# Reordered GpSimd and TensorE units, whole-tile ReLU with separate pooling, and split load semaphores in the two-layer interaction kernel

A Trainium2 kernel in raw Bass, reviewed for correctness before it was run.

## The reference

~~~python
import numpy as np
import jax
import jax.numpy as jnp
def _softmax(x, axis=-1):
    return jax.nn.softmax(x, axis=axis)
def _gelu(x):
    return jax.nn.gelu(x, approximate=True)
def _silu(x):
    return jax.nn.silu(x)
def _sigmoid(x):
    return jax.nn.sigmoid(x)
def _layernorm(x, axis=-1, eps=1e-05):
    m = jnp.mean(x, axis=axis, keepdims=True)
    v = jnp.var(x, axis=axis, keepdims=True)
    return (x - m) / jnp.sqrt(v + eps)
def _scatter_add(tgt, idx, src, axis=0):
    return tgt.at[idx].add(src)
def _segment_sum(src, seg, n):
    return jax.ops.segment_sum(src, seg, n)
kernel_name = 'mk_rec_standalone_d1_rec_r8_d2d4fa'
def setup_inputs(seed: int=0):
    np.random.seed(seed)
    _w = jnp.asarray
    def _rec_inputs():
        import jax
        import jax.numpy as jnp
        _rk = jax.random.key(seed)
        r_x = -0.000292821 + 1.00034 * jax.random.normal(jax.random.fold_in(_rk, 1), (512, 64, 64), jnp.float32)
        return r_x
    r_x = _rec_inputs()
    def _L0_rec_setup():
        import jax, jax.numpy as jnp
        import numpy as np
        B, F, D = (1024, 64, 64)
        key = jax.random.key(seed)
        ks = jax.random.split(key, 7)
        return {'x': jax.random.normal(ks[0], (B, F, D), dtype=jnp.float32), 'W1': jax.random.normal(ks[1], (F, F * F), dtype=jnp.float32) * 0.02, 'b1': jax.random.normal(ks[2], (F,), dtype=jnp.float32) * 0.02, 'W2': jax.random.normal(ks[3], (F, F * F), dtype=jnp.float32) * 0.02, 'b2': jax.random.normal(ks[4], (F,), dtype=jnp.float32) * 0.02, 'Wfc': jax.random.normal(ks[5], (1, 2 * F), dtype=jnp.float32) * 0.02, 'bfc': jax.random.normal(ks[6], (1,), dtype=jnp.float32) * 0.02}
    _L0_rec_all = _L0_rec_setup()
    _L0_rec_in = {k: v for k, v in _L0_rec_all.items() if k in ('W1', 'b1', 'W2', 'b2', 'Wfc', 'bfc')}
    del _L0_rec_all
    return {'r_x': r_x, 'L0_rec_W1': _L0_rec_in['W1'], 'L0_rec_b1': _L0_rec_in['b1'], 'L0_rec_W2': _L0_rec_in['W2'], 'L0_rec_b2': _L0_rec_in['b2'], 'L0_rec_Wfc': _L0_rec_in['Wfc'], 'L0_rec_bfc': _L0_rec_in['bfc']}
def reference(r_x, L0_rec_W1, L0_rec_b1, L0_rec_W2, L0_rec_b2, L0_rec_Wfc, L0_rec_bfc):
    import jax
    import jax.numpy as jnp
    def _L0_rec_ref(x, W1, b1, W2, b2, Wfc, bfc):
        import jax, jax.numpy as jnp
        import numpy as np
        B, F, D = (1024, 64, 64)
        b_, f0, d = x.shape
        x0 = x[:, :, None, :]
        h = x
        xs = []
        for W, b in ((W1, b1), (W2, b2)):
            z = (x0 * h[:, None, :, :]).reshape(b_, f0 * f0, d)
            h = jax.nn.relu(jnp.einsum('oc,bcd->bod', W, z) + b[None, :, None])
            xs.append(h)
        pooled = jnp.sum(jnp.concatenate(xs, axis=1), axis=2)
        return pooled @ Wfc.T + bfc
    y = _L0_rec_ref(r_x, L0_rec_W1, L0_rec_b1, L0_rec_W2, L0_rec_b2, L0_rec_Wfc, L0_rec_bfc)
    return y
_drawn_inputs = setup_inputs
def setup_inputs(seed=0):
    import zlib
    import numpy as np
    out = dict(_drawn_inputs(seed))
    spreads = {}
    factors = {'L0_rec_b2': 4.598}
    for name, (base, spread) in spreads.items():
        noise = np.random.default_rng([zlib.crc32(name.encode()), seed]).standard_normal(out[name].shape)
        drawn = base * np.exp(spread * noise) if base else spread * noise
        out[name] = jnp.asarray(drawn.astype(out[name].dtype))
    for name, factor in factors.items():
        out[name] = (out[name] * factor).astype(out[name].dtype)
    return out
~~~

## The kernel before

This version passed the check below.

~~~python
from contextlib import ExitStack
import numpy as np
import concourse.bass as bass
from concourse import mybir
ALU = mybir.AluOpType
ACT = mybir.ActivationFunctionType
F32 = mybir.dt.float32
P = 128
FEAT = 64
EMB = 64
BATCH = 512
TILE_B = 8
T = TILE_B * EMB
HALVES = 2
PAIRS = BATCH // (TILE_B * HALVES)
BLK = 4
NBLK = FEAT // BLK
MATCH = NBLK - 1
MAIN = MATCH * (NBLK // 2 - 1)
SPARE = MATCH * (NBLK // 2)
NSPARE = P - SPARE
SLOTS = 2 * BLK
DIAG = FEAT + FEAT // 2
C1 = BLK * BLK
C2 = SLOTS * BLK
KS = NBLK // 2 - 1
ORDER = [MATCH] + 2 * list(range(MATCH))
ORDER = ORDER[:1 + MATCH + 2 * KS]
XROWS = len(ORDER) * BLK
HROWS = (1 + MATCH + KS) * BLK
DVE_B = 3
V_RING = 3
G_RING = 2
DMA = 16
def partition_features():
    feats = np.zeros((P, SLOTS), np.int64)
    hblk = np.zeros(P, np.int64)
    four = np.arange(BLK)
    for n in range(MATCH):
        for k in range(1, KS + 1):
            p = n * KS + k - 1
            feats[p] = np.concatenate([(n + 2 * k) % MATCH * BLK + four, n * BLK + four])
            hblk[p] = (n + k) % MATCH
        feats[MAIN + n] = np.concatenate([MATCH * BLK + four, n * BLK + four])
        hblk[MAIN + n] = n
    for s in range(NSPARE):
        one, two = ORDER[s] * BLK, ORDER[s + NSPARE] * BLK
        feats[SPARE + s] = [one, one + 1, two, two + 1, one + 2, one + 3, two + 2, two + 3]
        hblk[SPARE + s] = MATCH
    return feats, hblk
def feature_order():
    return np.array([ORDER[r // BLK] * BLK + r % BLK for r in range(FEAT)])
def build(nc, x, w1, w1t, w2, bias, wfc, bfc, out):
    with ExitStack() as ctx:
        def sb(name, shape):
            return ctx.enter_context(nc.sbuf_tensor(name, shape, F32))
        def sem(name):
            return ctx.enter_context(nc.semaphore(name))
        xs = sb("xs", [P, 2, HALVES, SLOTS, T])
        hrep = sb("hrep", [P, HALVES, BLK, T])
        diag0 = sb("diag0", [DIAG, HALVES, T])
        diag1 = sb("diag1", [DIAG, HALVES, T])
        zv = sb("zv", [P, V_RING, HALVES, BLK, T])
        zg = sb("zg", [P, G_RING, HALVES, BLK, T])
        zd = sb("zd", [DIAG, HALVES, T])
        w1s = sb("w1s", [P, C1 + 1, FEAT])
        w2s = sb("w2s", [P, C2, FEAT])
        bias_s = sb("bias_s", [P, 2])
        wfc_s = sb("wfc_s", [P, 2, HALVES])
        bfc_s = sb("bfc_s", [HALVES, 1])
        h1 = sb("h1", [P, T])
        h2 = sb("h2", [P, T])
        pooled = sb("pooled", [P, 2, PAIRS, TILE_B])
        out_s = sb("out_s", [HALVES, PAIRS * TILE_B])
        w1t_s = zg[:, 0, 0].rearrange("p b t -> p (b t)")[:, 0:(C1 + 1) * FEAT].rearrange(
            "p (c o) -> p c o", o=FEAT)
        operand = [[ctx.enter_context(nc.psum_tensor(f"operand{b}{h}", [P, T], F32))
                    for h in range(HALVES)] for b in range(DVE_B)]
        acc1 = ctx.enter_context(nc.psum_tensor("acc1", [P, T], F32))
        acc2 = ctx.enter_context(nc.psum_tensor("acc2", [P, T], F32))
        h_dram = nc.dram_tensor("h_scratch", [2, HALVES * HROWS, T], F32, kind="Internal").ap()
        weights_loaded = sem("weights_loaded")
        w1_summed = sem("w1_summed")
        xa_loaded = [sem(f"xa_loaded{i}") for i in range(2)]
        xb_loaded = [sem(f"xb_loaded{i}") for i in range(2)]
        diag_loaded = sem("diag_loaded")
        operand_ready = sem("operand_ready")
        zv_ready = sem("zv_ready")
        zg_ready = sem("zg_ready")
        zd_ready = sem("zd_ready")
        zv_used = sem("zv_used")
        zg_used = sem("zg_used")
        zd_used = sem("zd_used")
        acc2_copied = sem("acc2_copied")
        h1_ready = sem("h1_ready")
        h2_ready = sem("h2_ready")
        h1_stored = sem("h1_stored")
        h_loaded = sem("h_loaded")
        final_ready = sem("final_ready")
        out_ready = sem("out_ready")
        out_stored = sem("out_stored")
        X_DMAS, DIAG_DMAS, STORE_DMAS, H_DMAS, W_DMAS = 5, 4, 4, 4, 6
        def v_units(phase, b):
            return phase * DVE_B + (b + 1)
        def halves(phase, b, h):
            return phase * (DVE_B * HALVES) + (b * HALVES + h + 1)
        def steps(eng, step):
            step(0, 0, 1)
            with eng.Fori(0, PAIRS // 2 - 2) as j:
                step(j * 2 + 1, 1, j + 2)
                step(j * 2 + 2, 0, j + 2)
            for s in range(PAIRS - 3, PAIRS):
                step(s, s % 2, (s + 1) // 2 + 1)
        def is_last(s):
            return isinstance(s, int) and s == PAIRS - 1
        def last_phase(s):
            return s * 3 + (2 if is_last(s) else 3)
        block = ctx.enter_context(nc.Block())
        @block.sync
        def _(sp):
            def rows(tensor, index, row, dims, run=BLK):
                whole = tensor[index]
                return bass.AP(tensor=whole.tensor, offset=whole.offset + row * T,
                               ap=[[step * T, n] for step, n in dims] + [[1, run * T]])
            def load_x(g, parity, part):
                loaded = (xa_loaded, xb_loaded)[part][parity]
                dst = xs[:, parity, :, part * BLK:(part + 1) * BLK, :]
                k_step = 2 * BLK if part == 0 else 0
                for h in range(HALVES):
                    sp.dma_start(dst[0:MAIN, h].rearrange("p a t -> p (a t)"),
                                 rows(x, g, h * XROWS + BLK + k_step,
                                      [[BLK, MATCH], [k_step, KS]])).then_inc(loaded, DMA)
                    two = BLK // 2
                    sp.dma_start(dst[SPARE:P, h].rearrange("p (v f) t -> p v (f t)", v=2),
                                 rows(x, g, h * XROWS + part * two,
                                      [[BLK, NSPARE], [NSPARE * BLK, 2]], two)
                                 ).then_inc(loaded, DMA)
                row, step = (0, 0) if part == 0 else (BLK, BLK)
                sp.dma_start(dst[MAIN:SPARE].rearrange("p h a t -> p h (a t)"),
                             rows(x, g, row, [[step, MATCH], [XROWS, HALVES]])
                             ).then_inc(loaded, DMA)
            def load_diag(g):
                xg = x[g]
                for dst, odd in ((diag0, 0), (diag1, 1)):
                    sp.dma_start(dst[0:FEAT], xg[:, 0:FEAT, :].rearrange("h r t -> r h t")
                                 ).then_inc(diag_loaded, DMA)
                    sp.dma_start(dst[FEAT:DIAG], xg[:, odd:FEAT:2, :].rearrange("h r t -> r h t")
                                 ).then_inc(diag_loaded, DMA)
            def spread_h1(g, parity):
                sp.wait_ge(h1_ready, g + 1)
                for h in range(HALVES):
                    sp.dma_start(h_dram[parity, h * HROWS:h * HROWS + FEAT, :], h1[h * FEAT:(h + 1) * FEAT, :]
                                 ).then_inc(h1_stored, DMA)
                    sp.dma_start(h_dram[parity, h * HROWS + FEAT:(h + 1) * HROWS, :],
                                 h1[h * FEAT + BLK:h * FEAT + BLK + KS * BLK, :]
                                 ).then_inc(h1_stored, DMA)
            def load_h(g, parity, stored):
                sp.wait_ge(h1_stored, stored)
                dst = hrep[:, :, :, :].rearrange("p h b t -> p h (b t)")
                for h in range(HALVES):
                    sp.dma_start(dst[0:MAIN, h], rows(h_dram, parity, h * HROWS + 2 * BLK,
                                                      [[BLK, MATCH], [BLK, KS]])
                                 ).then_inc(h_loaded, DMA)
                sp.dma_start(dst[MAIN:SPARE], rows(h_dram, parity, BLK,
                                                   [[BLK, MATCH], [HROWS, HALVES]])
                             ).then_inc(h_loaded, DMA)
                sp.dma_start(dst[SPARE:P], rows(h_dram, parity, 0, [[0, NSPARE], [HROWS, HALVES]])
                             ).then_inc(h_loaded, DMA)
            sp.dma_start(w1s[:, :, :], w1).then_inc(weights_loaded, DMA)
            sp.dma_start(w1t_s, w1t).then_inc(weights_loaded, DMA)
            load_x(0, 0, 1)
            load_x(0, 0, 0)
            load_diag(0)
            sp.dma_start(w2s[:, :, :], w2).then_inc(weights_loaded, DMA)
            sp.dma_start(bias_s[:, :], bias).then_inc(weights_loaded, DMA)
            sp.dma_start(wfc_s[:, :, :], wfc).then_inc(weights_loaded, DMA)
            sp.dma_start(bfc_s[:, :], bfc).then_inc(weights_loaded, DMA)
            load_x(1, 1, 1)
            load_x(1, 1, 0)
            sp.wait_ge(zd_ready, 1)
            load_diag(1)
            spread_h1(0, 0)
            load_h(0, 0, STORE_DMAS * DMA)
            def value(v):
                if not isinstance(v, int):
                    sp.compute_val(v)
                return v
            def step(s, parity, nth):
                if is_last(s):
                    return
                phase_done = value(halves(s * 3 + 1, DVE_B - 1, 1))
                g_phase_done = value(s * 6 + 4)
                phases_done = value(halves(s * 3 + 3, DVE_B - 1, 1))
                g_phases_done = value(s * 6 + 8)
                stored = value((s + 2) * (STORE_DMAS * DMA))
                more = not (isinstance(s, int) and s + 2 >= PAIRS)
                if more:
                    sp.wait_ge(zd_ready, s + 2)
                    load_diag(s + 2)
                    sp.wait_ge(zv_ready, phase_done)
                    sp.wait_ge(zg_ready, g_phase_done)
                    load_x(s + 2, parity, 0)
                spread_h1(s + 1, 1 - parity)
                sp.wait_ge(operand_ready, phases_done)
                sp.wait_ge(zg_ready, g_phases_done)
                load_h(s + 1, 1 - parity, stored)
                if more:
                    sp.wait_ge(zv_ready, phases_done)
                    load_x(s + 2, parity, 1)
            steps(sp, step)
            sp.wait_ge(out_ready, 1)
            sp.dma_start(out, out_s[:, :].rearrange("h (g b) -> h g b", b=TILE_B)
                         ).then_inc(out_stored, DMA)
            sp.wait_ge(out_stored, DMA)
        @block.scalar
        def _(act):
            def fill(phase, source):
                for b in range(DVE_B):
                    for h in range(HALVES):
                        if not (isinstance(phase, int) and phase == 0):
                            act.wait_ge(zv_ready, halves(phase - 1, b, h))
                        act.copy(operand[b][h][:, :], source(b, h)).then_inc(operand_ready, 1)
            def relu_and_pool(layer, g, source, dest, done):
                for b in range(TILE_B):
                    cols = slice(b * EMB, (b + 1) * EMB)
                    last = act.activation(dest[:, cols], source[:, cols], ACT.Relu,
                                          bias=bias_s[:, layer:layer + 1],
                                          accum_out=pooled[:, layer, g, b:b + 1])
                last.then_inc(done, 1)
            def layer1_end(g, phase):
                act.wait_ge(zv_used, v_units(phase, DVE_B - 1))
                if not (isinstance(g, int) and g == 0):
                    act.wait_ge(h1_stored, g * (STORE_DMAS * DMA))
                relu_and_pool(0, g, acc1, h1, h1_ready)
            def layer2_end(phase):
                act.wait_ge(zv_used, v_units(phase, DVE_B - 1))
                act.copy(h2[:, :], acc2[:, :]).then_inc(acc2_copied, 1)
            def layer2_pool(g):
                act.wait_ge(acc2_copied, g + 1)
                relu_and_pool(1, g, h2, h2, h2_ready)
            act.wait_ge(xb_loaded[0], X_DMAS * DMA)
            fill(0, lambda b, h: xs[:, 0, h, BLK + b, :])
            act.wait_ge(weights_loaded, W_DMAS * DMA)
            layer1_end(0, 0)
            def step(s, parity, nth):
                act.wait_ge(h_loaded, (s + 1) * (H_DMAS * DMA))
                fill(s * 3 + 1, lambda b, h: hrep[:, h, b, :])
                first = isinstance(s, int) and s == 0
                if not first:
                    layer2_end(s * 3)
                if not is_last(s):
                    act.wait_ge(xb_loaded[1 - parity], nth * (X_DMAS * DMA))
                    fill(s * 3 + 2, lambda b, h: xs[:, 1 - parity, h, BLK + b, :])
                if not first:
                    layer2_pool(s - 1)
                fill(last_phase(s), lambda b, h: hrep[:, h, b, :])
                if not is_last(s):
                    layer1_end(s + 1, s * 3 + 2)
            steps(act, step)
            layer2_end(last_phase(PAIRS - 1))
            layer2_pool(PAIRS - 1)
            act.wait_ge(final_ready, 1)
            act.activation(out_s[:, :], acc1[0:HALVES, 0:PAIRS * TILE_B], ACT.Identity,
                           bias=bfc_s[:, :]).then_inc(out_ready, 1)
        @block.vector
        def _(dve):
            def products(phase, parity, part):
                for b in range(DVE_B):
                    if not (isinstance(phase, int) and phase == 0):
                        dve.wait_ge(zv_used, v_units(phase - 1, b))
                    for h in range(HALVES):
                        dve.wait_ge(operand_ready, halves(phase, b, h))
                        dve.tensor_tensor(
                            zv[:, b, h, :, :], xs[:, parity, h, part * BLK:(part + 1) * BLK, :],
                            operand[b][h][:, :].unsqueeze(1).broadcast_to((P, BLK, T)),
                            ALU.mult).then_inc(zv_ready, 1)
            dve.wait_ge(xa_loaded[0], X_DMAS * DMA)
            products(0, 0, 0)
            dve.wait_ge(weights_loaded, W_DMAS * DMA)
            dve.tensor_tensor(w1s[:, :, :], w1s[:, :, :], w1t_s, ALU.add).then_inc(w1_summed, 1)
            def step(s, parity, nth):
                products(s * 3 + 1, parity, 0)
                if not is_last(s):
                    dve.wait_ge(xa_loaded[1 - parity], nth * (X_DMAS * DMA))
                    products(s * 3 + 2, 1 - parity, 0)
                products(last_phase(s), parity, 1)
            steps(dve, step)
        @block.gpsimd
        def _(pool):
            def products(phase, phase_parity, parity, part, value):
                if not (isinstance(phase, int) and phase < G_RING):
                    pool.wait_ge(zg_used, phase - (G_RING - 1))
                for h in range(HALVES):
                    pool.tensor_tensor(
                        zg[:, phase_parity, h, :, :], xs[:, parity, h, part * BLK:(part + 1) * BLK, :],
                        value(h).unsqueeze(1).broadcast_to((P, BLK, T)), ALU.mult
                    ).then_inc(zg_ready, 1)
            def diagonal(g):
                pool.wait_ge(diag_loaded, (g + 1) * (DIAG_DMAS * DMA))
                if not (isinstance(g, int) and g == 0):
                    pool.wait_ge(zd_used, g)
                pool.tensor_tensor(zd[:, :, :], diag0[:, :, :], diag1[:, :, :], ALU.mult
                                   ).then_inc(zd_ready, 1)
            pool.wait_ge(xa_loaded[0], X_DMAS * DMA)
            pool.wait_ge(xb_loaded[0], X_DMAS * DMA)
            diagonal(0)
            pool.wait_ge(w1_summed, 1)
            products(0, 0, 0, 0, lambda h: xs[:, 0, h, SLOTS - 1, :])
            diagonal(1)
            def step(s, parity, nth):
                pool.wait_ge(h_loaded, (s + 1) * (H_DMAS * DMA))
                products(s * 3 + 1, (1 + parity) % 2, parity, 0, lambda h: hrep[:, h, BLK - 1, :])
                if not is_last(s):
                    pool.wait_ge(xa_loaded[1 - parity], nth * (X_DMAS * DMA))
                    pool.wait_ge(xb_loaded[1 - parity], nth * (X_DMAS * DMA))
                    products(s * 3 + 2, parity, 1 - parity, 0,
                             lambda h: xs[:, 1 - parity, h, SLOTS - 1, :])
                    if not (isinstance(s, int) and s + 2 >= PAIRS):
                        diagonal(s + 2)
                products(last_phase(s), parity if is_last(s) else (1 + parity) % 2, parity, 1,
                         lambda h: hrep[:, h, BLK - 1, :])
            steps(pool, step)
        @block.tensor
        def _(pe):
            def chunk(acc, weights, z, first, last):
                rows = z(0).shape[0]
                for h in range(HALVES):
                    mm = pe.matmul(acc[h * FEAT:(h + 1) * FEAT, :], weights[0:rows], z(h),
                                   start=first, stop=last)
                return mm
            def unit(acc, weights, z, first, last):
                for a in range(BLK):
                    mm = chunk(acc, weights[:, a], lambda h: z[:, h, a, :],
                               first and a == 0, last and a == BLK - 1)
                return mm
            def phase_sum(phase, phase_parity, acc, weights, opens, closes):
                for turn, b in enumerate((0, 1, BLK - 1, DVE_B - 1)):
                    first, last = opens and turn == 0, closes and turn == BLK - 1
                    w = weights[:, b * BLK:(b + 1) * BLK]
                    if b < DVE_B:
                        pe.wait_ge(zv_ready, halves(phase, b, 1))
                        mm = unit(acc, w, zv[:, b], first, last)
                        mm.then_inc(zv_used, 1)
                    else:
                        pe.wait_ge(zg_ready, phase * HALVES + HALVES)
                        mm = unit(acc, w, zg[:, phase_parity], first, last)
                        mm.then_inc(zg_used, 1)
            def diagonal(g):
                pe.wait_ge(zd_ready, g + 1)
                if not (isinstance(g, int) and g == 0):
                    pe.wait_ge(h1_ready, g)
                chunk(acc1, w1s[0:DIAG, C1], lambda h: zd[:, h, :], True, False
                      ).then_inc(zd_used, 1)
            pe.wait_ge(weights_loaded, W_DMAS * DMA)
            pe.wait_ge(w1_summed, 1)
            diagonal(0)
            phase_sum(0, 0, acc1, w1s, False, True)
            def step(s, parity, nth):
                if not is_last(s):
                    diagonal(s + 1)
                if not (isinstance(s, int) and s == 0):
                    pe.wait_ge(acc2_copied, s)
                phase_sum(s * 3 + 1, (1 + parity) % 2, acc2, w2s[:, 0:C1], True, False)
                if not is_last(s):
                    phase_sum(s * 3 + 2, parity, acc1, w1s, False, True)
                phase_sum(last_phase(s), parity if is_last(s) else (1 + parity) % 2,
                          acc2, w2s[:, C1:C2], False, True)
            steps(pe, step)
            pe.wait_ge(h1_ready, PAIRS)
            pe.wait_ge(h2_ready, PAIRS)
            for layer in range(2):
                mm = pe.matmul(acc1[0:HALVES, 0:PAIRS * TILE_B], wfc_s[:, layer, :],
                               pooled[:, layer, :, :].rearrange("p g b -> p (g b)"),
                               start=(layer == 0), stop=(layer == 1))
            mm.then_inc(final_ready, 1)
def lay_out(r_x, W1, b1, W2, b2, Wfc, bfc):
    feats, hblk = partition_features()
    order = feature_order()
    tiles = r_x.reshape(PAIRS, HALVES, TILE_B, FEAT, EMB).transpose(0, 1, 3, 2, 4)
    tiles = tiles.reshape(PAIRS, HALVES, NBLK, BLK, T)
    x = tiles[:, :, ORDER].reshape(PAIRS, HALVES, XROWS, T)
    W1 = W1.reshape(FEAT, FEAT, FEAT)[order]
    W2 = W2.reshape(FEAT, FEAT, FEAT)[order]
    w1 = np.zeros((P, C1 + 1, FEAT), W1.dtype)
    w1t = np.zeros_like(w1)
    for b in range(BLK):
        for a in range(BLK):
            i, j = feats[:, a], feats[:, BLK + b]
            use = (np.arange(P) < SPARE) | (i // BLK == j // BLK)
            c = b * BLK + a
            w1[use, c] = W1[:, i, j].T[use]
            w1t[use, c] = W1[:, j, i].T[use]
    i = np.concatenate([order, order[0::2]])
    j = np.concatenate([order, order[1::2]])
    w1[:DIAG, C1] = W1[:, i, j].T
    w1t[FEAT:DIAG, C1] = W1[:, j, i].T[FEAT:]
    w2 = np.zeros((P, C2, FEAT), W2.dtype)
    for s in range(SLOTS):
        for b in range(BLK):
            c = (s // BLK) * C1 + b * BLK + s % BLK
            w2[:, c] = W2[:, feats[:, s], hblk * BLK + b].T
    bias = np.tile(np.stack([b1[order], b2[order]], axis=1), (HALVES, 1))
    wfc = np.zeros((P, 2, HALVES), Wfc.dtype)
    for h in range(HALVES):
        wfc[h * FEAT:(h + 1) * FEAT, :, h] = Wfc[0].reshape(2, FEAT)[:, order].T
    return {"x": x, "w1": w1, "w1t": w1t, "w2": w2, "bias": bias, "wfc": wfc,
            "bfc": np.tile(bfc.reshape(1, 1), (HALVES, 1))}
def kernel(r_x, L0_rec_W1, L0_rec_b1, L0_rec_W2, L0_rec_b2, L0_rec_Wfc, L0_rec_bfc):
    import concourse.bacc as bacc
    from concourse.bass_utils import run_bass_kernel_spmd
    given = (r_x, L0_rec_W1, L0_rec_b1, L0_rec_W2, L0_rec_b2, L0_rec_Wfc, L0_rec_bfc)
    arrays = {n: np.ascontiguousarray(a) for n, a in lay_out(*map(np.asarray, given)).items()}
    nc = bacc.Bacc("TRN2", target_bir_lowering=False, num_devices=1)
    args = [nc.dram_tensor(n, a.shape, F32, kind="ExternalInput").ap() for n, a in arrays.items()]
    out = nc.dram_tensor("out", (BATCH, 1), F32, kind="ExternalOutput").ap()
    build(nc, *args, out.rearrange("(g h b) o -> h g (b o)", h=HALVES, b=TILE_B))
    result = run_bass_kernel_spmd(nc, [arrays], core_ids=[0])
    return result.results[0]["out"]
~~~

## The change

The change aims to shorten the waits between engines. GpSimd computes the next tile's layer-1 product before it needs the spread h1. ScalarE frees each accumulator with one full-width ReLU and pools later from SBUF through a Copy with `accum_out`. The first weights and the two halves of the spread h1 get their own semaphores, so work can start as soon as its own data has landed.

~~~diff
--- before.py
+++ after.py
@@ -69,8 +69,9 @@
         wfc_s = sb("wfc_s", [P, 2, HALVES])
         bfc_s = sb("bfc_s", [HALVES, 1])
         h1 = sb("h1", [P, T])
         h2 = sb("h2", [P, T])
+        unread = sb("unread", [P, 2, T])
         pooled = sb("pooled", [P, 2, PAIRS, TILE_B])
         out_s = sb("out_s", [HALVES, PAIRS * TILE_B])
         w1t_s = zg[:, 0, 0].rearrange("p b t -> p (b t)")[:, 0:(C1 + 1) * FEAT].rearrange(
             "p (c o) -> p c o", o=FEAT)
@@ -79,8 +80,9 @@
         acc1 = ctx.enter_context(nc.psum_tensor("acc1", [P, T], F32))
         acc2 = ctx.enter_context(nc.psum_tensor("acc2", [P, T], F32))
         h_dram = nc.dram_tensor("h_scratch", [2, HALVES * HROWS, T], F32, kind="Internal").ap()
         weights_loaded = sem("weights_loaded")
+        w1_loaded = sem("w1_loaded")
         w1_summed = sem("w1_summed")
         xa_loaded = [sem(f"xa_loaded{i}") for i in range(2)]
         xb_loaded = [sem(f"xb_loaded{i}") for i in range(2)]
         diag_loaded = sem("diag_loaded")
@@ -90,17 +92,18 @@
         zd_ready = sem("zd_ready")
         zv_used = sem("zv_used")
         zg_used = sem("zg_used")
         zd_used = sem("zd_used")
-        acc2_copied = sem("acc2_copied")
         h1_ready = sem("h1_ready")
         h2_ready = sem("h2_ready")
+        h1_pooled = sem("h1_pooled")
+        h2_pooled = sem("h2_pooled")
         h1_stored = sem("h1_stored")
-        h_loaded = sem("h_loaded")
+        h_loaded = [sem(f"h_loaded{h}") for h in range(HALVES)]
         final_ready = sem("final_ready")
         out_ready = sem("out_ready")
         out_stored = sem("out_stored")
-        X_DMAS, DIAG_DMAS, STORE_DMAS, H_DMAS, W_DMAS = 5, 4, 4, 4, 6
+        X_DMAS, DIAG_DMAS, STORE_DMAS, H_DMAS, W_DMAS = 5, 4, 4, 3, 4
         def v_units(phase, b):
             return phase * DVE_B + (b + 1)
         def halves(phase, b, h):
             return phase * (DVE_B * HALVES) + (b * HALVES + h + 1)
@@ -110,8 +113,11 @@
                 step(j * 2 + 1, 1, j + 2)
                 step(j * 2 + 2, 0, j + 2)
             for s in range(PAIRS - 3, PAIRS):
                 step(s, s % 2, (s + 1) // 2 + 1)
+        def g_unit(s, n, parity):
+            n -= 1 if is_last(s) else 0
+            return s * 3 + n, (parity + n) % G_RING
         def is_last(s):
             return isinstance(s, int) and s == PAIRS - 1
         def last_phase(s):
             return s * 3 + (2 if is_last(s) else 3)
@@ -157,21 +163,18 @@
             def load_h(g, parity, stored):
                 sp.wait_ge(h1_stored, stored)
                 dst = hrep[:, :, :, :].rearrange("p h b t -> p h (b t)")
                 for h in range(HALVES):
-                    sp.dma_start(dst[0:MAIN, h], rows(h_dram, parity, h * HROWS + 2 * BLK,
-                                                      [[BLK, MATCH], [BLK, KS]])
-                                 ).then_inc(h_loaded, DMA)
-                sp.dma_start(dst[MAIN:SPARE], rows(h_dram, parity, BLK,
-                                                   [[BLK, MATCH], [HROWS, HALVES]])
-                             ).then_inc(h_loaded, DMA)
-                sp.dma_start(dst[SPARE:P], rows(h_dram, parity, 0, [[0, NSPARE], [HROWS, HALVES]])
-                             ).then_inc(h_loaded, DMA)
-            sp.dma_start(w1s[:, :, :], w1).then_inc(weights_loaded, DMA)
-            sp.dma_start(w1t_s, w1t).then_inc(weights_loaded, DMA)
+                    for lo, hi, row, dims in ((0, MAIN, 2 * BLK, [[BLK, MATCH], [BLK, KS]]),
+                                              (MAIN, SPARE, BLK, [[BLK, MATCH]]),
+                                              (SPARE, P, 0, [[0, NSPARE]])):
+                        sp.dma_start(dst[lo:hi, h], rows(h_dram, parity, h * HROWS + row, dims)
+                                     ).then_inc(h_loaded[h], DMA)
+            sp.dma_start(w1s[:, :, :], w1).then_inc(w1_loaded, DMA)
+            sp.dma_start(w1t_s, w1t).then_inc(w1_loaded, DMA)
+            load_diag(0)
             load_x(0, 0, 1)
             load_x(0, 0, 0)
-            load_diag(0)
             sp.dma_start(w2s[:, :, :], w2).then_inc(weights_loaded, DMA)
             sp.dma_start(bias_s[:, :], bias).then_inc(weights_loaded, DMA)
             sp.dma_start(wfc_s[:, :, :], wfc).then_inc(weights_loaded, DMA)
             sp.dma_start(bfc_s[:, :], bfc).then_inc(weights_loaded, DMA)
@@ -188,18 +191,18 @@
             def step(s, parity, nth):
                 if is_last(s):
                     return
                 phase_done = value(halves(s * 3 + 1, DVE_B - 1, 1))
-                g_phase_done = value(s * 6 + 4)
+                g_low_done = value(s * 6 + 6)
                 phases_done = value(halves(s * 3 + 3, DVE_B - 1, 1))
                 g_phases_done = value(s * 6 + 8)
                 stored = value((s + 2) * (STORE_DMAS * DMA))
                 more = not (isinstance(s, int) and s + 2 >= PAIRS)
                 if more:
                     sp.wait_ge(zd_ready, s + 2)
                     load_diag(s + 2)
                     sp.wait_ge(zv_ready, phase_done)
-                    sp.wait_ge(zg_ready, g_phase_done)
+                    sp.wait_ge(zg_ready, g_low_done)
                     load_x(s + 2, parity, 0)
                 spread_h1(s + 1, 1 - parity)
                 sp.wait_ge(operand_ready, phases_done)
                 sp.wait_ge(zg_ready, g_phases_done)
@@ -213,39 +216,46 @@
                          ).then_inc(out_stored, DMA)
             sp.wait_ge(out_stored, DMA)
         @block.scalar
         def _(act):
-            def fill(phase, source):
+            def fill(phase, source, h_loads=None):
                 for b in range(DVE_B):
                     for h in range(HALVES):
+                        if b == 0 and h_loads is not None:
+                            act.wait_ge(h_loaded[h], h_loads)
                         if not (isinstance(phase, int) and phase == 0):
                             act.wait_ge(zv_ready, halves(phase - 1, b, h))
                         act.copy(operand[b][h][:, :], source(b, h)).then_inc(operand_ready, 1)
-            def relu_and_pool(layer, g, source, dest, done):
+            def relu(layer, source, dest):
+                return act.activation(dest[:, :], source[:, :], ACT.Relu,
+                                      bias=bias_s[:, layer:layer + 1])
+            def pool_rows(layer, g, h, done):
+                if not (isinstance(g, int) and g == 0):
+                    act.wait_ge(done, g)
                 for b in range(TILE_B):
                     cols = slice(b * EMB, (b + 1) * EMB)
-                    last = act.activation(dest[:, cols], source[:, cols], ACT.Relu,
-                                          bias=bias_s[:, layer:layer + 1],
+                    last = act.activation(unread[:, layer, cols], h[:, cols], ACT.Copy,
                                           accum_out=pooled[:, layer, g, b:b + 1])
                 last.then_inc(done, 1)
             def layer1_end(g, phase):
                 act.wait_ge(zv_used, v_units(phase, DVE_B - 1))
                 if not (isinstance(g, int) and g == 0):
                     act.wait_ge(h1_stored, g * (STORE_DMAS * DMA))
-                relu_and_pool(0, g, acc1, h1, h1_ready)
+                relu(0, acc1, h1).then_inc(h1_ready, 1)
+                act.wait_ge(h1_ready, g + 1)
+                pool_rows(0, g, h1, h1_pooled)
             def layer2_end(phase):
                 act.wait_ge(zv_used, v_units(phase, DVE_B - 1))
-                act.copy(h2[:, :], acc2[:, :]).then_inc(acc2_copied, 1)
+                relu(1, acc2, h2).then_inc(h2_ready, 1)
             def layer2_pool(g):
-                act.wait_ge(acc2_copied, g + 1)
-                relu_and_pool(1, g, h2, h2, h2_ready)
+                act.wait_ge(h2_ready, g + 1)
+                pool_rows(1, g, h2, h2_pooled)
             act.wait_ge(xb_loaded[0], X_DMAS * DMA)
             fill(0, lambda b, h: xs[:, 0, h, BLK + b, :])
             act.wait_ge(weights_loaded, W_DMAS * DMA)
             layer1_end(0, 0)
             def step(s, parity, nth):
-                act.wait_ge(h_loaded, (s + 1) * (H_DMAS * DMA))
-                fill(s * 3 + 1, lambda b, h: hrep[:, h, b, :])
+                fill(s * 3 + 1, lambda b, h: hrep[:, h, b, :], (s + 1) * (H_DMAS * DMA))
                 first = isinstance(s, int) and s == 0
                 if not first:
                     layer2_end(s * 3)
                 if not is_last(s):
@@ -273,12 +283,12 @@
                         dve.tensor_tensor(
                             zv[:, b, h, :, :], xs[:, parity, h, part * BLK:(part + 1) * BLK, :],
                             operand[b][h][:, :].unsqueeze(1).broadcast_to((P, BLK, T)),
                             ALU.mult).then_inc(zv_ready, 1)
+            dve.wait_ge(w1_loaded, 2 * DMA)
+            dve.tensor_tensor(w1s[:, :, :], w1s[:, :, :], w1t_s, ALU.add).then_inc(w1_summed, 1)
             dve.wait_ge(xa_loaded[0], X_DMAS * DMA)
             products(0, 0, 0)
-            dve.wait_ge(weights_loaded, W_DMAS * DMA)
-            dve.tensor_tensor(w1s[:, :, :], w1s[:, :, :], w1t_s, ALU.add).then_inc(w1_summed, 1)
             def step(s, parity, nth):
                 products(s * 3 + 1, parity, 0)
                 if not is_last(s):
                     dve.wait_ge(xa_loaded[1 - parity], nth * (X_DMAS * DMA))
@@ -286,14 +296,14 @@
                 products(last_phase(s), parity, 1)
             steps(dve, step)
         @block.gpsimd
         def _(pool):
-            def products(phase, phase_parity, parity, part, value):
-                if not (isinstance(phase, int) and phase < G_RING):
-                    pool.wait_ge(zg_used, phase - (G_RING - 1))
+            def products(number, buffer, parity, part, value):
+                if not (isinstance(number, int) and number < G_RING):
+                    pool.wait_ge(zg_used, number - (G_RING - 1))
                 for h in range(HALVES):
                     pool.tensor_tensor(
-                        zg[:, phase_parity, h, :, :], xs[:, parity, h, part * BLK:(part + 1) * BLK, :],
+                        zg[:, buffer, h, :, :], xs[:, parity, h, part * BLK:(part + 1) * BLK, :],
                         value(h).unsqueeze(1).broadcast_to((P, BLK, T)), ALU.mult
                     ).then_inc(zg_ready, 1)
             def diagonal(g):
                 pool.wait_ge(diag_loaded, (g + 1) * (DIAG_DMAS * DMA))
@@ -307,19 +317,20 @@
             pool.wait_ge(w1_summed, 1)
             products(0, 0, 0, 0, lambda h: xs[:, 0, h, SLOTS - 1, :])
             diagonal(1)
             def step(s, parity, nth):
-                pool.wait_ge(h_loaded, (s + 1) * (H_DMAS * DMA))
-                products(s * 3 + 1, (1 + parity) % 2, parity, 0, lambda h: hrep[:, h, BLK - 1, :])
                 if not is_last(s):
                     pool.wait_ge(xa_loaded[1 - parity], nth * (X_DMAS * DMA))
                     pool.wait_ge(xb_loaded[1 - parity], nth * (X_DMAS * DMA))
-                    products(s * 3 + 2, parity, 1 - parity, 0,
+                    products(*g_unit(s, 1, parity), 1 - parity, 0,
                              lambda h: xs[:, 1 - parity, h, SLOTS - 1, :])
-                    if not (isinstance(s, int) and s + 2 >= PAIRS):
-                        diagonal(s + 2)
-                products(last_phase(s), parity if is_last(s) else (1 + parity) % 2, parity, 1,
-                         lambda h: hrep[:, h, BLK - 1, :])
+                for h in range(HALVES):
+                    pool.wait_ge(h_loaded[h], (s + 1) * (H_DMAS * DMA))
+                for part in range(2):
+                    products(*g_unit(s, 2 + part, parity), parity, part,
+                             lambda h: hrep[:, h, BLK - 1, :])
+                if not (isinstance(s, int) and s + 2 >= PAIRS):
+                    diagonal(s + 2)
             steps(pool, step)
         @block.tensor
         def _(pe):
             def chunk(acc, weights, z, first, last):
@@ -332,43 +343,49 @@
                 for a in range(BLK):
                     mm = chunk(acc, weights[:, a], lambda h: z[:, h, a, :],
                                first and a == 0, last and a == BLK - 1)
                 return mm
-            def phase_sum(phase, phase_parity, acc, weights, opens, closes):
-                for turn, b in enumerate((0, 1, BLK - 1, DVE_B - 1)):
-                    first, last = opens and turn == 0, closes and turn == BLK - 1
-                    w = weights[:, b * BLK:(b + 1) * BLK]
-                    if b < DVE_B:
-                        pe.wait_ge(zv_ready, halves(phase, b, 1))
-                        mm = unit(acc, w, zv[:, b], first, last)
-                        mm.then_inc(zv_used, 1)
-                    else:
-                        pe.wait_ge(zg_ready, phase * HALVES + HALVES)
-                        mm = unit(acc, w, zg[:, phase_parity], first, last)
-                        mm.then_inc(zg_used, 1)
+            def from_vector(phase, b, acc, weights, first=False, last=False):
+                pe.wait_ge(zv_ready, halves(phase, b, 1))
+                unit(acc, weights[:, b * BLK:(b + 1) * BLK], zv[:, b], first, last
+                     ).then_inc(zv_used, 1)
+            def from_gpsimd(number, buffer, acc, weights):
+                pe.wait_ge(zg_ready, number * HALVES + HALVES)
+                unit(acc, weights[:, (BLK - 1) * BLK:BLK * BLK], zg[:, buffer], False, False
+                     ).then_inc(zg_used, 1)
+            def layer1(phase, number, buffer):
+                from_vector(phase, 0, acc1, w1s)
+                from_vector(phase, 1, acc1, w1s)
+                from_gpsimd(number, buffer, acc1, w1s)
+                from_vector(phase, 2, acc1, w1s, last=True)
             def diagonal(g):
                 pe.wait_ge(zd_ready, g + 1)
                 if not (isinstance(g, int) and g == 0):
                     pe.wait_ge(h1_ready, g)
                 chunk(acc1, w1s[0:DIAG, C1], lambda h: zd[:, h, :], True, False
                       ).then_inc(zd_used, 1)
-            pe.wait_ge(weights_loaded, W_DMAS * DMA)
             pe.wait_ge(w1_summed, 1)
             diagonal(0)
-            phase_sum(0, 0, acc1, w1s, False, True)
+            layer1(0, 0, 0)
+            pe.wait_ge(weights_loaded, W_DMAS * DMA)
             def step(s, parity, nth):
                 if not is_last(s):
                     diagonal(s + 1)
                 if not (isinstance(s, int) and s == 0):
-                    pe.wait_ge(acc2_copied, s)
-                phase_sum(s * 3 + 1, (1 + parity) % 2, acc2, w2s[:, 0:C1], True, False)
-                if not is_last(s):
-                    phase_sum(s * 3 + 2, parity, acc1, w1s, False, True)
-                phase_sum(last_phase(s), parity if is_last(s) else (1 + parity) % 2,
-                          acc2, w2s[:, C1:C2], False, True)
+                    pe.wait_ge(h2_ready, s)
+                low, high = w2s[:, 0:C1], w2s[:, C1:C2]
+                for b in range(DVE_B):
+                    from_vector(s * 3 + 1, b, acc2, low, first=b == 0)
+                if not is_last(s):
+                    layer1(s * 3 + 2, *g_unit(s, 1, parity))
+                from_vector(last_phase(s), 0, acc2, high)
+                from_gpsimd(*g_unit(s, 2, parity), acc2, low)
+                from_vector(last_phase(s), 1, acc2, high)
+                from_gpsimd(*g_unit(s, 3, parity), acc2, high)
+                from_vector(last_phase(s), 2, acc2, high, last=True)
             steps(pe, step)
-            pe.wait_ge(h1_ready, PAIRS)
-            pe.wait_ge(h2_ready, PAIRS)
+            pe.wait_ge(h1_pooled, PAIRS)
+            pe.wait_ge(h2_pooled, PAIRS)
             for layer in range(2):
                 mm = pe.matmul(acc1[0:HALVES, 0:PAIRS * TILE_B], wfc_s[:, layer, :],
                                pooled[:, layer, :, :].rearrange("p g b -> p (g b)"),
                                start=(layer == 0), stop=(layer == 1))
~~~

## The check

The check is the build for the chip, then a run in the instruction-level simulator with its race detector on. The run must end, and the outputs must be finite and agree with the reference within bounds. The ways it can end:

A. it passes
B. a data race: two accesses to the same memory (SBUF, PSUM or DRAM) that nothing orders, a PSUM bank conflict among them
C. a semaphore race: a wait that different increments can meet, or an increment or clear that is not ordered with a wait and can change what the wait sees
D. deadlock or hang: instructions wait on each other for ever, whether the build finds the cycle, the simulator stops, or the run times out
E. NaN or inf turns up in an output or on the way
F. wrong values: finite, but they differ from the reference by more than the check allows
G. a read of memory that was never written or still holds another tile's data, or an access out of bounds
H. the build refuses the kernel: no space, an operand or instruction that the hardware rules do not allow, or a check of the builder such as low-precision accumulation
I. the chip stops the program with an error

## The review, before the run

**GpSimd ring (most changed).** Unit numbers run 0, then 3s+1, 3s+2, 3s+3 per step, and 94, 95 in the last step through `n -= 1 if is_last(s) else 0`. The buffer `(parity + n) % G_RING` equals number % 2 throughout; 94 gives (1+1)%2=0 and 95 gives 1. TensorE consumes in the same order: `layer1(s * 3 + 2, *g_unit(s, 1, parity))`, then units 2 and 3. Unit n waits for `zg_used` ≥ n-1, so unit n-2 has left the buffer. TensorE waits for 2n+2, which matches two increments per unit. Part 0 meets `low` and part 1 meets `high`, at columns 12 to 15, as `lay_out` places them.

**xs reuse.** The last GpSimd read of tile s part 0 is now unit 3s+2, done at `zg_ready` 6s+6. That is the new `g_low_done`. Part 1 and hrep end with unit 3s+3 at 6s+8, which is `g_phases_done`. The VectorE and ScalarE guards are unchanged and still cover their reads.

**hrep.** `load_h` issues three DMAs per half, so `H_DMAS` = 3 and the wait is (s+1)*48 on each semaphore. ScalarE waits per half at b == 0, before its first read of that half. GpSimd waits on both. The next load follows `operand_ready` for phase 3s+3 and `zg_ready` 6s+8, so no later increment can satisfy an older wait. The split row patterns address the same rows as before. Rewriting `h_dram` follows completion of the older loads, because the SP's waits sit behind both consumers' `h_loaded` waits.

**Weights.** `w1_loaded` reaches 32 before the sum. TensorE reads w1s after `w1_summed`, and w2s and wfc after `weights_loaded` 64 (four DMAs). ScalarE waits for 64 before touching bias. `w1t_s` aliases zg buffer 0, and the first GpSimd product still waits for `w1_summed`.

**PSUM.** acc1 is released by `h1_ready` after the full ReLU and reopened by `diagonal`, which waits `h1_ready` ≥ g. acc2 is released by `h2_ready` ≥ s. In both layers the closing unit is `from_vector(..., 2, ..., last=True)`, issued after every GpSimd unit. TensorE completes in order, so `zv_used` for b = 2 covers the whole group. The final matmuls wait on `h1_pooled` and `h2_pooled` at 32 before reading pooled.

**ScalarE to itself.** ReLU to pooling is ordered by `act.wait_ge(h1_ready, g + 1)` and `h2_ready, g + 1`. Overwriting `unread` is ordered by `act.wait_ge(done, g)`. Rewriting h1 or h2 after pooling has no direct wait. However, later fills raise `operand_ready`, and the chain through VectorE and TensorE returns as `zv_used` before the next ReLU. The old h2 overwrite relied on the same chain. The SP's h1 reads are covered by `h1_stored`.

**Deadlock.** `diagonal(s + 2)` now ends GpSimd step s. It needs `load_diag(s+2)`, which waits for `zd_ready` s+2 from the end of step s-1 and stands behind SP's waits of step s-1. It also needs `zd_used` s+2, from the start of TensorE step s. SP's wait for unit 3s+2 needs tile s+1 and h tile s, both issued in SP step s-1, and unit 3s consumed in TensorE step s-1. No edge points forward. In the prologue, `diagonal(1)` itself waits only for the first diagonal matmul and `load_diag(1)`.

**Space.** The SBUF total is about 199,964 bytes per partition including `unread`, against roughly 208 KiB usable (Trainium skill, "SBUF — State Buffer"). PSUM stays at eight banks.

**Numerics.** Only the fp32 summation order changes, and the Copy sums values already rectified.

**Least trusted.** `pool_rows` deserves the least trust: Copy with `accum_out` is a new form here, and `wait_ge(done, g)` is a runtime wait for zero on the first loop trip of layer 2. A wait for ≥ 0 is simply satisfied, and nothing earlier exists to order.

Chances: A 88%, B 4%, C 1%, D 2%, E 0.5%, F 1.5%, G 0.5%, H 2%, I 0.5%.

Forecast: A

## The result

The version passed the check.

## An earlier try

An earlier version of this change failed with a data race:

~~~text
RaceCondition: Single-core race (core 0)
WRITE(unread) without proper synchronization with prior op WRITE(unread) which is Activation instruction #8, but this WRITE is only synchronized with Activation instructions through #7.
Prior Instruction I-390 : ACT Activation wait:S[h1_ready]>=1 out=[dt.float32@unread_set:[[64, 128], [1, 64]], dt.float32@pooled_set:[[512, 128], [1, 1]]] in=[dt.float32@h1_set:[[512, 128], [1, 64]], 0, 1, 0] func=ActivationFunctionType.Copy 
Current Instruction I-391 : ACT Activation out=[dt.float32@unread_set:[[64, 128], [1, 64]], dt.float32@pooled_set+1:[[512, 128], [1, 1]]] in=[dt.float32@h1_set+64:[[512, 128], [1, 64]], 0, 1, 0] func=ActivationFunctionType.Copy 
~~~

From that version to this one:

~~~diff
--- before.py
+++ after.py
@@ -70,7 +70,7 @@
         bfc_s = sb("bfc_s", [HALVES, 1])
         h1 = sb("h1", [P, T])
         h2 = sb("h2", [P, T])
-        unread = sb("unread", [P, EMB])
+        unread = sb("unread", [P, 2, T])
         pooled = sb("pooled", [P, 2, PAIRS, TILE_B])
         out_s = sb("out_s", [HALVES, PAIRS * TILE_B])
         w1t_s = zg[:, 0, 0].rearrange("p b t -> p (b t)")[:, 0:(C1 + 1) * FEAT].rearrange(
@@ -228,24 +228,27 @@
             def relu(layer, source, dest):
                 return act.activation(dest[:, :], source[:, :], ACT.Relu,
                                       bias=bias_s[:, layer:layer + 1])
-            def pool_rows(layer, g, h):
+            def pool_rows(layer, g, h, done):
+                if not (isinstance(g, int) and g == 0):
+                    act.wait_ge(done, g)
                 for b in range(TILE_B):
-                    last = act.activation(unread[:, :], h[:, b * EMB:(b + 1) * EMB], ACT.Copy,
+                    cols = slice(b * EMB, (b + 1) * EMB)
+                    last = act.activation(unread[:, layer, cols], h[:, cols], ACT.Copy,
                                           accum_out=pooled[:, layer, g, b:b + 1])
-                return last
+                last.then_inc(done, 1)
             def layer1_end(g, phase):
                 act.wait_ge(zv_used, v_units(phase, DVE_B - 1))
                 if not (isinstance(g, int) and g == 0):
                     act.wait_ge(h1_stored, g * (STORE_DMAS * DMA))
                 relu(0, acc1, h1).then_inc(h1_ready, 1)
                 act.wait_ge(h1_ready, g + 1)
-                pool_rows(0, g, h1).then_inc(h1_pooled, 1)
+                pool_rows(0, g, h1, h1_pooled)
             def layer2_end(phase):
                 act.wait_ge(zv_used, v_units(phase, DVE_B - 1))
                 relu(1, acc2, h2).then_inc(h2_ready, 1)
             def layer2_pool(g):
                 act.wait_ge(h2_ready, g + 1)
-                pool_rows(1, g, h2).then_inc(h2_pooled, 1)
+                pool_rows(1, g, h2, h2_pooled)
             act.wait_ge(xb_loaded[0], X_DMAS * DMA)
             fill(0, lambda b, h: xs[:, 0, h, BLK + b, :])
             act.wait_ge(weights_loaded, W_DMAS * DMA)
~~~

## Why

The pooling scratch decides the result, because it is where the earlier try failed. There all eight Copies wrote one `unread` of `[P, EMB]`. The tool named the second Copy of tile 0 (`h1_set+64`, `pooled_set+1`) against the first. It said the second was ordered "only synchronized with Activation instructions through #7".

The count fits. Six fills of phase 0 and one ReLU make #1 to #7, and the first Copy is #8. `act.wait_ge(h1_ready, g + 1)` reaches the ReLU and no further. Being next in ScalarE's program order did not count as order between the two writes.

In this version `unread[:, layer, cols]` gives each Copy of a group its own 64 columns, and each layer its own half. The eight writes no longer overlap, so they need no wait among themselves. `pooled[:, layer, g, b:b + 1]` was already separate for each b.

Reuse by the next tile is ordered by `act.wait_ge(done, g)`, since the last Copy of each group raises `done`. If "through #7" means every earlier ScalarE instruction as well, the wait on the current ReLU would already cover the previous tile's Copies, and the `done` wait would be spare. The two repairs came together, and neither was run alone.

**h1 and h2 rewritten.** The next ReLU overwrites what the previous Copies read. The fills after those Copies raise `operand_ready`. VectorE then raises `zv_ready`, TensorE raises `zv_used`, and the ReLU waits for `zv_used`. For h2, `layer2_pool(s - 1)` stands before `fill(last_phase(s), ...)`, and the next ReLU waits on that fill's phase. Moving the pooling below that fill would cut this chain. In the last step no `layer1_end` follows, so no wait on `h1_ready` would stand in its place. Not run.

**Readers of pooled.** `h1_ready` now means only that the ReLU has ended. TensorE therefore waits for `h1_pooled` and `h2_pooled` at 32, and each is raised once for each of 32 tiles. With the old final wait on `h2_ready`, the matmul could have read the last tile's layer-2 sums while they were still being written. Not run.

**GpSimd ring.** Units 0 to 95 use buffer number % 2 on both sides. In step 31 only two units remain, and `n -= 1 if is_last(s) else 0` numbers them 94 and 95. Suppose that line were missing. GpSimd makes part 0 and then part 1; TensorE consumes part 0 and then part 1. TensorE would wait at part 0 for `zg_ready` 192 while it stood at 190. GpSimd would wait before part 1 for `zg_used` 95 while it stood at 94, and that increment follows TensorE's wait. This is counted from the code, not run.

**xs part 0.** Its last GpSimd reader moved to unit 3s+2, which ends at `zg_ready` 6s+6, the new `g_low_done`. The old value 6s+4 would admit `load_x(s + 2, parity, 0)` while that unit still reads. Not run.

**Loads.** Each half of hrep takes three DMAs, so (s+1)*48 on its own `h_loaded[h]` needs all of them. `w1_loaded` at 32 covers both inputs of the W1 sum. `zg` buffer 0, which `w1t_s` shares, stays closed to GpSimd until `w1_summed`.

The pass does not show which waits are necessary, nor whether the new order is faster.

## On a chip

The simulator pass gives no timing, so whether the reordering saves time on a chip is open; nothing shown measures it. Pooling by a Copy with `accum_out` rests on the skill page "ScalarE activation tables: per-element evaluation and per-set limits", which says the accumulator output adds the fp32 results along the free dimension. No chip run of this kernel is shown.

## The review in hindsight

The forecast was right. The steps that carried it were the unit numbering worked out to 94 and 95, the shift of the xs guard to 6s+6, and the chain through `zv_used` for h1 and h2.

There is one real gap, at the place that broke the earlier try. The review says "Overwriting `unread` is ordered by `act.wait_ge(done, g)`". That wait stands once before the loop over b, so it orders tile against tile only. It says nothing of the eight Copies inside one group, which have no wait between them. What closes that case is `unread[:, layer, cols]`, and the review never states that these columns are disjoint. The same sentence would have been just as true of a version with the wait added but `unread` still 64 columns wide, where by the earlier tool message the race would remain.

The review did name `pool_rows` as the least trusted place, but its reasons were the Copy form and the wait for zero.

## What to carry to other kernels

When a side output nobody reads is added as scratch, treat it as a buffer like any other: the race detector here refused two ScalarE instructions in a row that wrote the same scratch with no wait between them. Check overlap inside one group of instructions and between groups separately, because a wait before the loop says nothing of the first. When one operation is split into two, go through every wait on the old semaphore and decide which half each waiter needs.
